# A change to a kernel

A Trainium2 kernel in Tile for eight cores. Each change is traced through the code before it is run; then its result is given, and at the end why.

## The inputs

From the reference program:

~~~python
kernel_name = 'mk_decoder_postln_d1_seqx_r8_197fe4'
~~~

The reference program's inputs, by name, type and shape, before any split over the cores:

~~~text
x: bfloat16 [16, 56, 256]
ctx_1024: bfloat16 [16, 1500, 128]
L0_attn_Wq: bfloat16 [16, 256, 16]
L0_attn_bq: bfloat16 [16, 16]
L0_attn_Wk: bfloat16 [16, 256, 16]
L0_attn_bk: bfloat16 [16, 16]
L0_attn_Wv: bfloat16 [16, 256, 16]
L0_attn_bv: bfloat16 [16, 16]
L0_attn_Wo: bfloat16 [256, 256]
L0_attn_bo: bfloat16 [256]
L0_xattn_Wq: bfloat16 [256, 2048]
L0_xattn_Wk: bfloat16 [128, 2048]
L0_xattn_Wv: bfloat16 [128, 2048]
L0_xattn_Wo: bfloat16 [2048, 256]
L0_xattn_gq: bfloat16 [128]
L0_xattn_gk: bfloat16 [128]
L0_ffn_proj1: bfloat16 [1024, 256]
L0_ffn_proj1_bias: bfloat16 [1024]
L0_ffn_proj2: bfloat16 [256, 1024]
L0_ffn_proj2_bias: bfloat16 [256]
L0_ffn_gate_w: bfloat16 [256, 8]
~~~

## The kernel

This version passes the check below. Parts that the changes do not touch are left out, as marked.

~~~python
import ml_dtypes
import numpy as np
import concourse.bass as bass
import concourse.tile as tile
from concourse import mybir
F32 = mybir.dt.float32
BF16 = mybir.dt.bfloat16
AF = mybir.ActivationFunctionType
OP = mybir.AluOpType
AX = mybir.AxisListType
H = 16
Q = 56
NB = 2
NEG = -3.0e38
ROWS = ("core_a", "core_b", "hbm")
GROUP = [list(range(8))]
def input_shard_spec():
    return {
        "x": (ROWS, None, None),
        "ctx_1024": (ROWS, None, None),
    }
def tables():
    p = np.arange(128)
    ident = np.eye(128)
    causal = np.where((np.arange(64)[None, :] <= (p % 64)[:, None]) & (np.arange(64)[None, :] < Q), 0.0, NEG)
    quad = ((p // 16) % 4)[:, None] == np.arange(4)[None, :]
    half = (p // 64)[:, None] == np.arange(2)[None, :]
    return np.concatenate([ident, causal, quad, half], axis=1).astype(ml_dtypes.bfloat16)
class Psum:
    def __init__(self, make, pool):
        self.pools = pool if isinstance(pool, tuple) else None
        self.pool = pool[0] if self.pools else pool
        self.make, self.tile, self.users, self.slot = make, None, 0, None
    def __call__(self):
        if self.tile is None:
            self.tile = self.make(self.pool)
        return self.tile
class Plan:
    HOP, SLACK, SELF, EPS = 0.19, 0.3, 0.09, 0.06
    margin = 0.2
    def __init__(self, slots, start):
        self.ops, self.slots, self.start = [], {k: [start] * n for k, n in slots.items()}, start
    def op(self, alts, fn=None, after=(), use=(), pri=0.0, at=0.0, tag=None):
        if isinstance(alts, tuple):
            alts = [(alts[0], alts[1], fn)]
        o = dict(
            choices=alts,
            after=[a for a in after if a is not None and a["end"] is None],
            use=list(use),
            base=pri,
            at=at,
            tag=tag,
            end=None,
            eng=None,
        )
        self.ops.append(o)
        return o
    def keep_warm(self, out):
        last, more = None, []
        for c in out:
            if c[3]["eng"] == "pe":
                if last is not None and any(a <= last < b for a, b in self.windows):
                    n = int((c[0] - last - self.margin) / 0.06)
                    if n > 0:
                        more.append((last + 0.001, -1, lambda n=n: self.filler(n), c[3]))
                last = c[3]["end"]
        return sorted(out + more, key=lambda c: c[:2])
    def run(self, variants=((None, 1.5),)):
        if len(variants) > 1:
            variants = [min(variants, key=lambda v: self.simulate(*v)[0])]
        self.end, out = self.simulate(*variants[0])
        for c in self.keep_warm(out):
            c[2]()
    def simulate(self, shift, ahead):
        free = {e: self.start for e in ("pe", "act", "dve", "pool")}
        slots = {k: list(v) for k, v in self.slots.items()}
# ... lines 77 to 88 left out
        def settle(o, eng, end):
            o["eng"], o["end"] = eng, end
            for u in o["use"]:
                u.users -= 1
                u.last = max(u.last, end)
                if u.users == 0 and u.slot is not None:
                    slots[u.pool].append(u.last + self.HOP)
            for k in o["kids"]:
                k["left"] -= 1
                if k["left"] == 0:
                    admit(k)
# ... lines 100 to 153 left out
        return max(free.values()), out
def mm(*cols):
    return sum(max(0.022, c / 2350.0) for c in cols)
def t_act(n, psum=True, ptr=0):
    return 0.000833 * n + (0.051 if psum else 0.093) + 0.093 * ptr
def t_dve(n, rate=1.04):
    return 0.00104 / 1.04 * rate * n + 0.07
def kernel(tc: tile.TileContext, ins: dict, outs: list) -> None:
    nc = tc.nc
    ins = {k: v[tuple(slice(None) for _ in v.shape)] for k, v in ins.items()}
    out = outs[0][:, :, :]
    pe, act, dve, pool, sp = nc.tensor, nc.scalar, nc.vector, nc.gpsimd, nc.sync
# ... lines 166 to 173 left out
    ):
        P = Plan({"kp": 5, "av": 2}, 8.8)
        def wt(name, shape, dt=BF16):
            return W.tile(shape, dt, name=name)
        def kp(name, shape, dt=F32, pool="kp"):
            return Psum(lambda p: {"kp": KP, "av": AV}[p].tile(shape, dt, name=name, tag=p), pool)
        def st(name, shape, dt, bufs):
            box = []
            def get():
                if not box:
                    box.append(S.tile(shape, dt, name=name, tag=name, bufs=bufs))
                return box[0]
            return get
        tab = wt("tab", [128, 198])
        ctxn = wt("ctxn", [128, NB, 12, 130])
        wk = wt("wk", [128, H * 128])
        wv = wt("wv", [128, H * 128])
# ... lines 191 to 193 left out
        p1T = wt("p1T", [128, 2, 1024])
        p2T = wt("p2T", [128, 8, 256])
        sq_w = wt("sq_w", [128, H, 2, 16])
        sk_w = wt("sk_w", [128, H, 2, 16])
# ... lines 198 to 200 left out
        names = ("L0_attn_bq", "L0_attn_bk", "L0_attn_bv", "L0_attn_bo", "L0_xattn_gq", "L0_xattn_gk",
                 "L0_ffn_proj1_bias", "L0_ffn_proj2_bias")
        sizes = (256, 256, 256, 256, 128, 128, 1024, 256)
        row = {n: wt("r_" + n, [1, s]) for n, s in zip(names, sizes)}
        idle = wt("idle", [128, 512])
        ones = wt("ones", [128, 128])
        cx = ins["ctx_1024"]
        ctxT = wt("ctxT", [128, NB, 1536])
        tailT = wt("tailT", [128, NB, 16])
        def ld_ctx(eng, b):
            eng.dma_start(ctxn[:, b, 0:11, 0:128], cx[b][0:1408, :].rearrange("(t p) c -> p t c", p=128))
            eng.dma_start(ctxn[0:92, b, 11, 0:128], cx[b][1408:1500, :])
        def ld_ctxT(eng, b, lo, hi):
            eng.dma_start(ctxT[:, b, lo : min(hi, 1488)], cx[b][lo : min(hi, 1488), :], transpose=True)
            if hi == 1500:
                eng.dma_start(tailT[:, b, :], cx[b][1484:1500, :], transpose=True)
# ... lines 217 to 219 left out
        def ld_row(eng, nm):
            n = ins[nm]
            n = n.rearrange("h d -> (h d)") if len(n.shape) == 2 else n
            eng.dma_start(row[nm][:], n.rearrange("(o e) -> o e", o=1))
        with tc.manual_schedule():
            dve.memset(x_in[:], 0.0)
            dve.memset(ones[:], 1.0)
            dve.memset(idle[:], 0.0)
            act.dma_start(x_in[0:Q, :], ins["x"][0])
# ... lines 229 to 235 left out
            act.dma_start(wk[:, 0:1024], ins["L0_xattn_Wk"][:, 0:1024])
            act.preload_act_table_set("natural_log_exp_and_others")
            sp.dma_start(sv_w[:], so_d["v"])
            sp.dma_start(wk[:, 1024:2048], ins["L0_xattn_Wk"][:, 1024:2048])
# ... lines 240 to 248 left out
            ld_ctxT(sp, 1, 0, 1500)
            ld_ctx(sp, 1)
            sp.dma_start(wv[:], ins["L0_xattn_Wv"])
            sp.dma_start(wo[:], ins["L0_xattn_Wo"].rearrange("(h p) e -> p h e", p=128))
            sp.dma_start(p1T[:], ins["L0_ffn_proj1"], transpose=True)
            sp.dma_start(p2T[:], ins["L0_ffn_proj2"], transpose=True)
        AT = dict(x=11.9, tab=11.4, sq=12.9, sk=13.8, wk0=15.3, c00=14.6, sv=16.2, wk1=17.0, c01=17.7, so=18.1,
                  wkT=18.8, wq0=20.4, wq1=22.0, c02=22.8, n0=25.0, c10=26.5, c11=26.5, c12=26.5, n1=28.6,
                  wv=30.1, wo=33.4, p1=36.0, p2=38.0, bias=15.0)
        ident = tab[:, 0:128]
        causal = tab[:, 128:192]
        quad = tab[:, 192:196]
        half = tab[:, 196:198]
        epsk = wt("epsk", [128, 1], F32)
        dve.memset(epsk[:], 128.0e-5)
        eps1 = wt("eps1", [128, 1], F32)
        dve.memset(eps1[:], 1.0e-5)
        pool.memset(ctxn[:, :, :, 128:130], 1.0)
        x2 = wt("x2", [128, 256])
        dve.memset(x2[:], 0.0)
        def rsqrt_op(dst, src, bias, n, scale=1.0, **kw):
            def go():
                tmp = S.tile([128, n], F32, name="ln_tmp", tag="ln_tmp")
                act.activation(tmp[:], src(), AF.Ln, bias=bias, scale=scale)
                act.activation(dst(), tmp[:], AF.Exp, scale=-0.5)
            return P.op(("act", 2 * t_act(n) + 0.1), go, **kw)
        def copy_op(dst, src, n, bf16, **kw):
            return P.op(
                [
                    ("dve", t_dve(n, 0.52 if bf16 else 1.04), lambda: dve.tensor_copy(dst(), src())),
                    ("act", t_act(n), lambda: act.copy(dst(), src())),
                ],
                **kw,
            )
        def layernorm_ops(r, dst, p0, n, after, use, pri):
            sl = slice(p0, p0 + n)
            stt = st("st", [128, 6], F32, 3)
            mv = st("mv", [128, 2], F32, 3)
            lt = st("lt", [128, 1], F32, 3)
            rstd = st("rstd", [128, 1], F32, 3)
            def stats():
                dve.bn_stats(stt()[sl], r())
                dve.bn_aggr(mv()[sl], stt()[sl])
            def root():
                act.activation(lt()[sl], mv()[sl, 1:2], AF.Ln, bias=eps1[sl])
                act.activation(rstd()[sl], lt()[sl], AF.Exp, scale=-0.5)
            mid = st("mid", [128, 256], F32, 3)
            a = P.op(("dve", 0.48), stats, after=after, use=use, pri=pri)
            a_r = P.op(("act", 0.42), root, after=[a], pri=pri)
            a = P.op(
                ("dve", 0.4),
                lambda: dve.tensor_scalar(mid()[sl], r(), mv()[sl, 0:1], None, op0=OP.subtract),
                after=[a],
                use=use,
                pri=pri,
            )
            return P.op(
                ("dve", 0.25),
                lambda: dve.tensor_scalar(dst, mid()[sl], rstd()[sl], None, op0=OP.mult),
                after=[a, a_r],
                pri=pri,
            )
        warm = kp("warm", [128, 512], pool="av")
        def warm_up():
            for _ in range(6):
                pe.matmul(warm()[:], lhsT=ones[:], rhs=idle[:], start=True, stop=True)
        P.op(("pe", 2.4), warm_up, use=[warm], pri=-20, at=9.2)
        X = -10.0
        tp = kp("tp", [128, 2, 128], BF16)
        def x_transpose():
            for c in range(2):
                pe.transpose(tp()[:, c, :], x_in[:].rearrange("t (p j) -> t j p", j=2)[:, c, :], ident)
        a_tp = P.op(("pe", mm(128, 128)), x_transpose, use=[tp], pri=X, at=max(AT["x"], AT["tab"]))
        xT = wt("xT", [128, 2, 128])
        a_xT = P.op(("dve", 0.2), lambda: dve.tensor_copy(xT[:], tp()[:]), after=[a_tp], use=[tp], pri=X)
        xT2 = wt("xT2", [128, 2, NB, 2, 64])
        a_xT2 = P.op(
            ("pool", 1.1),
            lambda: pool.tensor_copy(
                xT2[:].rearrange("p c b r k -> p (c b) r k"),
                xT[:].rearrange("p c (b k) -> p (c b) k", b=NB).unsqueeze(2).to_broadcast([128, 4, 2, 64]),
            ),
            after=[a_xT],
# ... lines 332 to 334 left out
        def masked(u):
            pe.matmul(
                s_ps[u]()[:],
                lhsT=ident,
                rhs=causal.unsqueeze(1).to_broadcast([128, 8, 64]),
                start=True,
                stop=False,
                skip_group_check=True,
            )
        a_mask = [
            P.op(("pe", mm(512)), lambda u=u: masked(u), use=[s_ps[u]], pri=X, at=AT["tab"]) for u in range(2)
        ]
        qkw = [wt(f"qkw{i}", [128, 2, H, 16]) for i in range(2)]
        a_w = []
        for i, (raw, key) in enumerate(((sq_w, "sq"), (sk_w, "sk"))):
            src, dst = raw[:].rearrange("p h j d -> p j h d"), qkw[i]
            a_w.append(
                P.op(
                    [
                        ("dve", 0.2, lambda s=src, d=dst: dve.tensor_copy(d[:], s)),
                        ("act", 0.52, lambda s=src, d=dst: act.copy(d[:], s)),
                    ],
                    pri=X,
# ... lines 358 to 361 left out
        def project(i):
            for m in range(2):
                for c in range(2):
                    pe.matmul(
# ... lines 366 to 368 left out
                        start=(c == 0),
                        stop=False,
                    )
                pe.matmul(
                    qk_ps[i]()[:, m, :],
                    lhsT=row[("L0_attn_bq", "L0_attn_bk")[i]][:, 128 * m : 128 * m + 128],
                    rhs=ones[0:1, :],
                    start=False,
                    stop=True,
                )
        a_qk = [
            P.op(("pe", mm(*[128] * 6)), lambda i=i: project(i), after=[a_xT, a_w[i]], use=[qk_ps[i]], pri=X)
            for i in range(2)
        ]
        qT = wt("qT", [128, 2, 128])
        a_qT = P.op(
            ("act", t_act(256)),
            lambda: act.activation(qT[:], qk_ps[0]()[:], AF.Copy, scale=0.25),
            after=[a_qk[0]],
            use=[qk_ps[0]],
            pri=X,
        )
        kbd = wt("kbd", [128, 2, NB, 4, 64])
        quad32 = wt("quad32", [128, 4], F32)
        a_q32 = P.op(("act", 0.1), lambda: act.copy(quad32[:], quad), pri=X, at=AT["tab"])
        def spread_k():
            for m in range(2):
                dve.tensor_mul(
                    kbd[:, m, :, 0:2],
                    qk_ps[1]()[:, m, :].rearrange("p (b k) -> p b k", b=NB).unsqueeze(2).to_broadcast([128, NB, 2, 64]),
                    quad[:, 0:2].unsqueeze(1).unsqueeze(3).to_broadcast([128, NB, 2, 64]),
                )
        def spread_k2():
            for j in range(2, 4):
                act.activation(
                    kbd[:, :, :, j, :].rearrange("p m b k -> p (m b) k"),
                    qk_ps[1]()[:].rearrange("p m (b k) -> p (m b) k", b=NB),
                    AF.Copy,
                    scale=quad32[:, j : j + 1],
                )
# ... lines 409 to 418 left out
        def scores(u):
            for m in range(2):
                for b in range(NB):
                    pe.matmul(
                        s_ps[u]()[64 * b : 64 * b + 64, 4 * m : 4 * m + 4, :],
                        lhsT=qT[64 * u : 64 * u + 64, m, 64 * b : 64 * b + 64],
                        rhs=kbd[64 * u : 64 * u + 64, m, b],
                        start=False,
                        stop=True,
                        skip_group_check=True,
                    )
        def prob_t(u, ps):
            for g in range(4):
                pe.transpose(ps()[:, g, :], prob[u][:, 2 * g : 2 * g + 2, :], ident)
        def weigh(u):
            for g in range(4):
                pair = 4 * (g // 2) + 2 * u + g % 2
                for b in range(NB):
                    pe.matmul(
                        y_ps()[64 * b : 64 * b + 64, pair, :],
                        lhsT=pT[u][:, g, 64 * b : 64 * b + 64],
                        rhs=vbd[:, b, pair, :],
                        start=True,
                        stop=True,
                    )
# ... lines 444 to 472 left out
        def project_v():
            for b in range(NB):
                for c in range(2):
                    pe.matmul(
                        v_ps()[:, b, :],
                        lhsT=xT2[:, c, b].rearrange("p r k -> p (r k)"),
                        rhs=sv_w[:, :, c, :],
                        start=(c == 0),
                        stop=False,
                    )
                pe.matmul(v_ps()[:, b, :], lhsT=ones[0:1, :], rhs=row["L0_attn_bv"][:], start=False, stop=True)
        def spread_v():
            dve.tensor_mul(
                vbd[:, :, :, 0:32].rearrange("p b g (r d) -> p (b g) r d", r=2),
                v_ps()[:].rearrange("p b (g r d) -> p (b g) r d", g=8, r=2),
                half.unsqueeze(1).unsqueeze(3).to_broadcast([128, 16, 2, 16]),
            )
# ... lines 490 to 504 left out
        def mean():
            dve.reciprocal(rs[:], y_ps()[:, :, 32:34])
            dve.tensor_mul(
                y[:],
                y_ps()[:, :, 0:32].rearrange("p g (r d) -> p g r d", r=2),
                rs[:].unsqueeze(3).to_broadcast([128, 8, 2, 16]),
            )
        a = P.op(("dve", 0.6), mean, after=a_y, use=[y_ps], pri=X)
        yt_ps = kp("yt_ps", [128, 2, 128], BF16)
        def y_transpose():
            for m in range(2):
                pe.transpose(yt_ps()[:, m, :], y[:, 4 * m : 4 * m + 4], ident)
# ... lines 517 to 519 left out
        o_ps = kp("o_ps", [128, 256])
        def project_o(part):
            if part == 0:
                pe.matmul(o_ps()[:], lhsT=ident, rhs=x_in[:], start=True, stop=False)
                pe.matmul(o_ps()[:], lhsT=ones[0:1, :], rhs=row["L0_attn_bo"][:], start=False, stop=False)
            else:
                for m in range(2):
                    pe.matmul(o_ps()[:], lhsT=yT[:, m, :], rhs=so_w[:, m, :], start=False, stop=(m == 1))
# ... lines 528 to 532 left out
        def x1_transpose():
            for c in range(2):
                pe.transpose(x1t_ps()[:, c, :], x1[:, 128 * c : 128 * c + 128], ident)
        a = P.op(("pe", mm(128, 128)), x1_transpose, after=[a_x1], use=[x1t_ps], pri=X)
        x1T = wt("x1T", [128, 2, 128])
        a_x1T = P.op(("dve", 0.2), lambda: dve.tensor_copy(x1T[:], x1t_ps()[:]), after=[a], use=[x1t_ps], pri=X)
# ... lines 539 to 545 left out
        def bound():
            dve.tensor_reduce(gmax[:], g2r[:], axis=AX.X, op=OP.max, apply_absolute_value=True)
            dve.tensor_scalar(flag[:], gmax[:], 5.0, None, op0=OP.is_gt)
        a = P.op(
            ("dve", 0.2),
            lambda: dve.tensor_mul(g2r[:], row["L0_xattn_gq"][:], row["L0_xattn_gk"][:]),
            at=16.0,
        )
# ... lines 554 to 560 left out
        a_g2 = P.op(("dve", 0.07), lambda: dve.tensor_copy(g2[:], g2_ps()[:]), after=[a], use=[g2_ps])
        qp = wt("qp", [128, NB, H, Q])
        gather8 = wt("gather8", [128, 8, 128])
        spread8 = wt("spread8", [128, 8, 128])
# ... lines 565 to 567 left out
        P.op(
            ("pool", 1.0),
            lambda: pool.tensor_copy(spread8[:], ident[:, 0:128:16].unsqueeze(2).to_broadcast([128, 8, 128])),
            at=AT["tab"] + 1.5,
            pri=-1.0,
        )
        def queries(b, g, pri):
            q_ps = kp("q_ps", [128, 8, Q])
            qs = st("qs", [128, 8, Q], BF16, 4)
            qr = st("qr", [128, 8, Q], BF16, 4)
            rq = st("rq", [128, Q], BF16, 4)
            m_ps = kp("m_ps", [128, 9, Q])
            rqb = st("rqb", [128, 8 * Q], BF16, 4)
            qp_ps = kp("qp_ps", [128, 8, Q])
            def proj():
                for i in range(8):
                    h = 8 * g + i
                    for c in range(2):
                        pe.matmul(
                            q_ps()[:, i, :],
                            lhsT=wq[:, c, 128 * h : 128 * h + 128],
                            rhs=x1T[:, c, 64 * b : 64 * b + Q],
                            start=(c == 0),
                            stop=(c == 1),
                        )
            def fold():
                for i in range(8):
                    pe.matmul(qp_ps()[:, i], lhsT=wkT[:, 8 * g + i, :], rhs=qr()[:, i, :], start=True, stop=True)
            a0 = P.op(("pe", mm(*[56] * 16)), proj, after=[a_x1T], use=[q_ps], pri=pri, at=AT["wq1"])
            a = P.op(("act", t_act(448)), lambda: act.activation(qs()[:], q_ps()[:], AF.Square), after=[a0], use=[q_ps], pri=pri)
            a1 = P.op(("dve", t_dve(448)), lambda: dve.tensor_scalar(qr()[:], q_ps()[:], g2[:], None, op0=OP.mult), after=[a0, a_g2], use=[q_ps], pri=pri)
            def lengths():
                for i in range(8):
                    pe.matmul(m_ps()[:, 8, :], lhsT=gather8[:, i, :], rhs=qs()[:, i, :], start=(i == 0), stop=(i == 7))
            def spread():
                for i in range(8):
                    pe.matmul(m_ps()[:, i, :], lhsT=spread8[:, i, :], rhs=rq()[:], start=True, stop=True)
            a = P.op(("pe", mm(*[56] * 8)), lengths, after=[a], use=[m_ps], pri=pri)
            a = rsqrt_op(lambda: rq()[:], lambda: m_ps()[:, 8, :], eps1[:], Q, scale=1.0 / 128, after=[a], use=[m_ps], pri=pri)
            a = P.op(("pe", mm(*[56] * 8)), spread, after=[a], use=[m_ps], pri=pri)
            a = copy_op(
                lambda: rqb()[:], lambda: m_ps()[:, 0:8].rearrange("p a b -> p (a b)"), 448, False, after=[a], use=[m_ps], pri=pri
            )
            a1 = P.op(("pe", mm(*[56] * 8)), fold, after=[a1], use=[qp_ps], pri=pri)
            return P.op(
                ("dve", t_dve(448)),
                lambda: dve.tensor_mul(
# ... lines 615 to 621 left out
            )
        a_qp = {(b, g): queries(b, g, X + 1 if b == 0 else 4.2) for b in range(NB) for g in range(2)}
        def blk_cols(blk):
            return 512 if blk % 3 < 2 else 476
        def tile_rows(tt):
            return 128 if tt < 11 else 92
        def ctx_ready(blk, pri):
            b, k = divmod(blk, 3)
            if k < 2:
                return None
            return P.op(
                ("pool", 0.1),
                lambda: pool.tensor_copy(ctxT[:, b, 1488:1500], tailT[:, b, 4:16]),
                pri=-40,
                at=AT[f"c{b}{k}"],
            )
        ss_all = SSP.tile([128, 512], F32, name="ss_all")
        dve.memset(ss_all[:], 1.0)
        ss_ps = ss_all[:, 0:384].rearrange("p (a t h) -> p a t h", a=6, t=4)
        rk = wt("rk", [128, 6, 4, H], F32)
        final = wt("final", [128, 256])
        def norms(blk, pri):
            a_ct = ctx_ready(blk, pri)
            b, k = divmod(blk, 3)
            n = blk_cols(blk)
            done = []
            for h in range(H):
                ps = kp("k_ps", [128, 512], pool=("av", "kp") if blk < 2 else "kp")
                sq = st("sq", [128, 512], BF16, 14)
                kc = st("kc", [128, 512], BF16, 5)
                pick = {}
                def proj(h=h, ps=ps):
                    pe.matmul(
                        ps()[:, 0:n],
                        lhsT=wk[:, 128 * h : 128 * h + 128],
                        rhs=ctxT[:, b, 512 * k : 512 * k + n],
                        start=True,
                        stop=True,
                    )
                def by_act(ps=ps, sq=sq):
                    act.activation(sq()[:, 0:n], ps()[:, 0:n], AF.Square)
                def by_dve(ps=ps, kc=kc):
                    dve.tensor_copy(kc()[:, 0:n], ps()[:, 0:n])
                def by_pool(sq=sq, kc=kc):
                    pool.tensor_mul(sq()[:, 0:n], kc()[:, 0:n], kc()[:, 0:n])
                def reduce(h=h, sq=sq):
                    for t in range(4):
                        m = tile_rows(4 * k + t)
                        pe.matmul(
                            ss_ps[0:m, blk, t, h : h + 1],
                            lhsT=sq()[:, 128 * t : 128 * t + m],
                            rhs=ones[:, 0:1],
                            start=True,
                            stop=True,
                        )
                a = P.op(("pe", mm(512)), proj, after=[a_ct], use=[ps], pri=pri + h / 16, at=max(AT["wk0" if h < 8 else "wk1"], AT[f"c{b}{k}"]))
                e = P.op([("act", t_act(503), by_act), ("dve", t_dve(503), by_dve, None)], after=[a], use=[ps], pri=pri + h / 16)
                a = P.op(lambda e=e, f=by_pool: [("pool", 1.09, f)] if e["eng"] == "dve" else [], after=[e], pri=pri + h / 16)
                done.append(P.op(("pe", 0.085), reduce, after=[a], pri=pri + h / 16 - 0.2))
            return rsqrt_op(
                lambda: rk[:, blk].rearrange("p a b -> p (a b)"),
                lambda: ss_ps[:, blk].rearrange("p a b -> p (a b)"),
                epsk[:],
                64,
                after=done,
                pri=pri - 0.3,
            )
        def weighted(b, av, tt, pr):
            m = tile_rows(tt)
            for i in range(7):
                w_ = pr()[0:m, 128 * i : 128 * i + 128]
                if i < 6:
                    parts = [(av[i // 3], 129 * (i % 3), 0, 129)]
                else:
                    parts = [(av[0], 387, 0, 125), (av[1], 387, 125, 129)]
                for a_, at, lo, hi in parts:
                    pe.matmul(
                        a_()[:, at : at + hi - lo],
                        lhsT=w_,
                        rhs=ctxn[0:m, b, tt, lo:hi],
                        start=(tt == 0 and i % 3 == 0 and i < 6),
                        stop=(tt == 11),
                        skip_group_check=True,
                    )
        def attend(blk, av, a_rk, last, pri):
            b = blk // 3
            for t in range(4):
                tt = 4 * (blk % 3) + t
                m = tile_rows(tt)
                sc = st("sc", [128, H, Q], F32, 3)
                pr = st("pr", [128, H * Q], BF16, 5)
                both = []
                for g in range(2):
                    ps = kp("st_ps", [128, 8, Q])
                    def score(g=g, tt=tt, m=m, ps=ps):
                        pe.matmul(
                            ps()[0:m],
                            lhsT=ctxT[:, b, 128 * tt : 128 * tt + m],
                            rhs=qp[:, b, 8 * g : 8 * g + 8, :],
                            start=True,
                            stop=True,
                        )
                    def scale(g=g, t=t, m=m, ps=ps, sc=sc):
                        dve.tensor_mul(
                            sc()[0:m, 8 * g : 8 * g + 8],
                            ps()[0:m],
                            rk[0:m, blk, t, 8 * g : 8 * g + 8].unsqueeze(2).to_broadcast([m, 8, Q]),
                        )
                    a = P.op(("pe", mm(448)), score, after=[a_rk, a_qp[b, g]], use=[ps], pri=pri, tag=12 * b + tt)
                    both.append(P.op(("dve", t_dve(448)), scale, after=[a], use=[ps], pri=pri, tag=12 * b + tt))
                a = P.op(
                    ("act", t_act(896, False)),
                    lambda sc=sc, pr=pr, m=m: act.activation(pr()[0:m], sc()[0:m].rearrange("p a b -> p (a b)"), AF.Exp),
                    after=both,
                    pri=pri, tag=12 * b + tt,
                )
                last = P.op(("pe", mm(*[129] * 7) + 0.01), lambda tt=tt, pr=pr: weighted(b, av, tt, pr), after=[a, last], use=av, pri=pri, tag=12 * b + tt)
            return last
        def attend_shifted(b, av):
            def scaled(tt):
                blk, t, m = 3 * b + tt // 4, tt % 4, tile_rows(tt)
                sc = S.tile([128, H, Q], F32, name="sc", tag="sc", bufs=3)
                for g in range(2):
                    ps = KP.tile([128, 8, Q], F32, name="sf_ps", tag="kp")
                    pe.matmul(
                        ps[0:m],
                        lhsT=ctxT[:, b, 128 * tt : 128 * tt + m],
                        rhs=qp[:, b, 8 * g : 8 * g + 8, :],
                        start=True,
                        stop=True,
                    )
                    dve.tensor_mul(
                        sc[0:m, 8 * g : 8 * g + 8],
                        ps[0:m],
                        rk[0:m, blk, t, 8 * g : 8 * g + 8].unsqueeze(2).to_broadcast([m, 8, Q]),
                    )
                return sc[0:m].rearrange("p a b -> p (a b)"), m
            top = wt(f"top{b}", [128, H * Q], F32)
            dve.memset(top[:], -3.0e38)
            for tt in range(12):
                sc, m = scaled(tt)
                dve.tensor_max(top[0:m], top[0:m], sc)
            topb = S.tile([128, H * Q], BF16, name="topb", tag="topb", bufs=1)
            dve.tensor_copy(topb[:], top[:])
            tt_ps = KP.tile([128, 7, 128], BF16, name="tt_ps", tag="kp")
            for i in range(7):
                pe.transpose(tt_ps[:, i, :], topb[:, 128 * i : 128 * i + 128], ident)
            m32 = S.tile([128, 7], F32, name="m32", tag="m32", bufs=1)
            dve.tensor_reduce(m32[:], tt_ps[:], axis=AX.X, op=OP.max)
            mrep = S.tile([128, 7, 128], BF16, name="mrep", tag="mrep", bufs=1)
            dve.tensor_copy(mrep[:], m32[:].unsqueeze(2).to_broadcast([128, 7, 128]))
            for i in range(7):
                mb_ps = KP.tile([128, 128], F32, name="mb_ps", tag="kp")
                pe.matmul(mb_ps[:], lhsT=mrep[:, i, :], rhs=ident, start=True, stop=True)
                dve.tensor_copy(top[:, 128 * i : 128 * i + 128], mb_ps[:])
            for tt in range(12):
                sc, m = scaled(tt)
                dve.tensor_sub(sc, sc, top[0:m])
                pr = S.tile([128, H * Q], BF16, name="pr", tag="pr", bufs=5)
                act.activation(pr[0:m], sc, AF.Exp)
                weighted(b, av, tt, lambda pr=pr: pr)
        PARTS = ((0, 6), (6, 11), (11, 16))
        def values(b, av, last, pri):
            p0 = 64 * b
            rows_ = slice(p0, p0 + Q)
            an = st("an", [128, 7, 128], BF16, 2)
            rd = st("rd", [128, 7], F32, 2)
            aT = st("aT", [128, H * Q], BF16, 2)
            oT = st("oT", [128, H, Q], BF16, 2)
            def v(k):
                return av[k]()[:, 0:387].rearrange("p (n c) -> p n c", c=129)
            def recip():
                for k in range(2):
                    dve.reciprocal(rd()[:, 3 * k : 3 * k + 3], v(k)[:, :, 128])
                dve.reciprocal(rd()[:, 6:7], av[1]()[:, 390:391])
            def norm(k):
                dve.tensor_mul(
                    an()[:, 3 * k : 3 * k + 3, :],
                    v(k)[:, :, 0:128],
                    rd()[:, 3 * k : 3 * k + 3].unsqueeze(2).to_broadcast([128, 3, 128]),
                )
            def norm6():
                dve.tensor_scalar(an()[:, 6, 0:125], av[0]()[:, 387:512], rd()[:, 6:7], None, op0=OP.mult)
            def norm1():
                for i in range(3, 6):
                    act.activation(an()[:, i, :], v(1)[:, i - 3, 0:128], AF.Copy, scale=rd()[:, i : i + 1])
                act.activation(an()[:, 6, 125:128], av[1]()[:, 387:390], AF.Copy, scale=rd()[:, 6:7])
            a_r = P.op(("dve", 0.25), recip, after=[last], use=av, pri=pri)
            n0 = P.op(("dve", t_dve(384)), lambda: norm(0), after=[a_r], use=av, pri=pri)
            n6 = P.op(("dve", t_dve(125) + 0.1), norm6, after=[a_r], use=av, pri=pri)
            n1 = P.op(("act", 0.9), norm1, after=[a_r], use=av, pri=pri)
            at_ps = [kp("at_ps", [128, 3, 128], BF16), kp("at_ps", [128, 4, 128], BF16)]
            def trans(k):
                for i in range(3 + k):
                    pe.transpose(at_ps[k]()[:, i, :], an()[:, 3 * k + i, :], ident)
            a0 = P.op(("pe", mm(*[128] * 3)), lambda: trans(0), after=[n0], use=[at_ps[0]], pri=pri)
            a1 = P.op(("pe", mm(*[128] * 4)), lambda: trans(1), after=[n1, n6], use=[at_ps[1]], pri=pri)
            a0 = copy_op(lambda: aT()[:, 0:384], lambda: at_ps[0]()[:].rearrange("p a b -> p (a b)"), 384, True, after=[a0], use=[at_ps[0]], pri=pri)
            a1 = copy_op(lambda: aT()[:, 384:896], lambda: at_ps[1]()[:].rearrange("p a b -> p (a b)"), 512, True, after=[a1], use=[at_ps[1]], pri=pri)
            a_o = []
            for lo, hi in PARTS:
                ps = kp("ot_ps", [128, hi - lo, Q])
                def head(lo=lo, hi=hi, ps=ps):
                    for h in range(lo, hi):
                        pe.matmul(
                            ps()[:, h - lo, :],
                            lhsT=wv[:, 128 * h : 128 * h + 128],
                            rhs=aT()[:, Q * h : Q * h + Q],
                            start=True,
                            stop=True,
                        )
                a = P.op(("pe", mm(*[64] * (hi - lo))), head, after=[a0] + ([a1] if hi > 6 else []), use=[ps], pri=pri, at=AT["wv"])
                a_o.append(copy_op(lambda lo=lo, hi=hi: oT()[:, lo:hi], lambda ps=ps: ps()[:], Q * (hi - lo), False, after=[a], use=[ps], pri=pri))
            xt = kp("xot_ps", [128, 2, Q])
            xo = kp("xo_ps", [128, 256])
            xoT = st("xoT", [128, 2, Q], BF16, 2)
            def resid():
                pe.matmul(xo()[rows_], lhsT=ident[:, p0 : p0 + Q], rhs=x1[:], start=True, stop=False, skip_group_check=True)
            def out_proj(lo, hi):
                for h in range(lo, hi):
                    for c in range(2):
                        pe.matmul(
                            xt()[:, c, :],
                            lhsT=wo[:, h, 128 * c : 128 * c + 128],
                            rhs=oT()[:, h, :],
                            start=(h == 0 and c == 0),
                            stop=(h == 15),
                            skip_group_check=True,
                        )
            def back():
                for c in range(2):
                    pe.matmul(
                        xo()[rows_, 128 * c : 128 * c + 128],
                        lhsT=xoT()[:, c, :],
                        rhs=ident,
                        start=False,
                        stop=True,
                        skip_group_check=True,
                    )
            a = None
            for (lo, hi), o_ in zip(PARTS, a_o):
                a = P.op(("pe", mm(*[64] * (2 * (hi - lo)))), lambda lo=lo, hi=hi: out_proj(lo, hi), after=[a, o_], use=[xt], pri=pri, at=AT["wo"])
            a = P.op(("dve", t_dve(112)), lambda: dve.tensor_copy(xoT()[:], xt()[:]), after=[a], use=[xt], pri=pri)
            a_r = P.op(("pe", mm(256)), resid, after=[a0], use=[xo], pri=pri)
            a = P.op(("pe", mm(128, 128)), back, after=[a, a_r], use=[xo], pri=pri)
            return layernorm_ops(lambda: xo()[rows_], x2[rows_], p0, Q, [a], [xo], pri), a
        def ffn(parts):
            after, ahead = [p_[0] for p_ in parts], [p_[1] for p_ in parts]
            X = -30
            xt_ps = kp("xt_ps", [128, 2, 128], BF16)
            x2T = S.tile([128, 2, 128], BF16, name="x2T", tag="x2T")
            hT = S.tile([128, 8, 128], BF16, name="hT", tag="hT")
            def trans():
                for c in range(2):
                    pe.transpose(xt_ps()[:, c, :], x2[:, 128 * c : 128 * c + 128], ident)
            a = a_x2t = P.op(("pe", mm(128, 128)), trans, after=after, use=[xt_ps], pri=X)
            a_t = P.op(("dve", 0.2), lambda: dve.tensor_copy(x2T[:], xt_ps()[:]), after=[a], use=[xt_ps], pri=X)
            a_h = []
            for g in range(2):
                ps = kp("h_ps", [128, 4, 128])
                def bias(g=g, ps=ps):
                    for i in range(4):
                        j = 4 * g + i
                        pe.matmul(
                            ps()[:, i, :],
                            lhsT=row["L0_ffn_proj1_bias"][:, 128 * j : 128 * j + 128],
                            rhs=ones[0:1, :],
                            start=(i == 0),
                            stop=False,
                            skip_group_check=True,
                        )
                def up(g=g, ps=ps):
                    for i in range(4):
                        j = 4 * g + i
                        for c in range(2):
                            pe.matmul(
                                ps()[:, i, :],
                                lhsT=p1T[:, c, 128 * j : 128 * j + 128],
                                rhs=x2T[:, c, :],
                                start=False,
                                stop=(c == 1),
                                skip_group_check=True,
                            )
                a = P.op(("pe", mm(*[128] * 4)), bias, after=ahead, use=[ps], pri=X)
                a = P.op(("pe", mm(*[128] * 8)), up, after=[a, a_t], use=[ps], pri=X)
                a_h.append(
                    P.op(
                        ("act", t_act(512)),
                        lambda g=g, ps=ps: act.activation(hT[:, 4 * g : 4 * g + 4, :], ps()[:], AF.Gelu),
                        after=[a],
                        use=[ps],
                        pri=X,
                    )
                )
            P.op(("act", 1.3), lambda: act.preload_act_table_set("natural_log_exp_and_others"), after=a_h, pri=X)
            f_ps = kp("f_ps", [128, 256])
            def bias2():
                pe.matmul(f_ps()[:], lhsT=ones[0:1, :], rhs=row["L0_ffn_proj2_bias"][:], start=True, stop=False)
            def resid():
                pe.matmul(f_ps()[:], lhsT=ident, rhs=x2[:], start=False, stop=False)
            def down(g):
                for j in range(4 * g, 4 * g + 4):
                    pe.matmul(f_ps()[:], lhsT=hT[:, j, :], rhs=p2T[:, j, :], start=False, stop=(j == 7))
            a = P.op(("pe", mm(256)), bias2, after=ahead, use=[f_ps], pri=X)
            a = P.op(("pe", mm(256)), resid, after=after + [a, a_x2t], use=[f_ps], pri=X)
            for g in range(2):
                a = P.op(("pe", mm(*[256] * 4)), lambda g=g: down(g), after=[a, a_h[g]], use=[f_ps], pri=X)
            layernorm_ops(lambda: f_ps()[:], final[:], 0, 128, [a], [f_ps], X)
        a_rk = [norms(blk, 1.0 + blk) for blk in range(6)]
        av = [kp(f"av{k}", [128, 512], pool="av") for k in range(2)]
        last = None
        for blk in range(3):
            last = attend(blk, av, a_rk[blk], last, 1.0)
        x2_0 = values(0, av, last, 3.0)
        av2 = [kp(f"av{k}", [128, 512], pool="av") for k in range(2)]
        last = None
        for blk in range(3, 6):
            last = attend(blk, av2, a_rk[blk], last, 1.0)
        def filler(n):
            for _ in range(n):
                pe.matmul(ss_all[:, 384:512], lhsT=ones[:], rhs=idle[:, 0:128], start=True, stop=True)
        unsafe = []
        def read_flag():
            unsafe.append(nc.values_load(flag[0:1, 0:1], skip_runtime_bounds_check_because="only compared with 0"))
        P.op(("pool", 0.1), read_flag, after=[a_flag], at=50.0, pri=-40)
        behind = []
        mark = wt("mark", [1, 1])
        P.op(("pool", 0.06), lambda: behind.append(pool.memset(mark[:], 0.0)), at=60.0, pri=-40)
        ffn([x2_0, values(1, av2, last, -20)])
        P.filler, P.windows = filler, [(9.0, 24.0), (80.0, 200.0)]
        engines = {getattr(mybir.EngineType, n) for n in ("PE", "Activation", "DVE", "Pool")}
        with tc.manual_schedule(engines=engines):
            rng = np.random.default_rng(7)
            variants = [
                (lambda j, a=a, r=r: (a + r * j) / 16, ahead)
                for a in (20, 30, 40, 50)
                for r in (1.4, 1.9, 2.4, 2.9)
                for ahead in (1.0, 1.6, 2.4)
            ]
            for _ in range(80):
                at_ = rng.uniform(15, 55) + rng.uniform(1.2, 3.2) * np.arange(24) + rng.uniform(-4, 4, 24)
                variants.append((lambda j, at_=at_: at_[j] / 16, rng.uniform(0.8, 2.6)))
            P.run(variants)
            end = P.end
            with tc.If(unsafe[0] != 0):
                again = []
                for b in range(NB):
                    attend_shifted(b, av2)
                    P = Plan({"kp": 5, "av": 0}, end)
                    again.append(values(b, av2, None, 0.0))
                    if b == 1:
                        ffn(again)
                    P.filler, P.windows = filler, []
                    P.run()
        every = wt("every", [128, 8, 256])
        tc.hold_ready_signals(GROUP, behind[0].ins)
        with tc.collective(replica_groups=GROUP, shared_outs=[every[:]], sems=1) as cc:
            (recv,) = cc.sems
            cc.remote_dma_broadcast_einops(every[:], final[:], remote_sem=recv, repeat="R p f -> S p R f")
            cc.wait_inc(recv, 16, acquire=[every[:]])
        o4 = out.rearrange("(r b) i e -> b i r e", b=NB)
        for b in range(NB):
            nc.sync.dma_start(o4[b], every[64 * b : 64 * b + Q])
~~~

## The check

Each version is built for the chip and then run in the instruction-level simulator with its race detector on. The run must end, and the outputs must be finite and agree with the reference within bounds. A version can fail by a data race, a semaphore race, a deadlock, NaN or inf, wrong values, a read of memory that it has not written, or a refusal by the build. The simulator fills memory that was never written with NaN and refuses most reads of bytes that still belong to an earlier tile. Tile gives a tile its slot at its first write; tiles of one tag take their slots in the order in which the code first writes them, while other ready work may be reordered; a deadlock over slots is found when the kernel is built.

## Change 1, to the kernel above

~~~diff
--- before.py
+++ after.py
@@ -264,8 +264,9 @@
         eps1 = wt("eps1", [128, 1], F32)
         dve.memset(eps1[:], 1.0e-5)
         pool.memset(ctxn[:, :, :, 128:130], 1.0)
-        x2 = wt("x2", [128, 256])
-        dve.memset(x2[:], 0.0)
+        mhalf = wt("mhalf", [128, 1], F32)
+        dve.memset(mhalf[:], -0.5)
+        x2 = [wt(f"x2{b}", [128, 256]) for b in range(NB)]
         def rsqrt_op(dst, src, bias, n, scale=1.0, **kw):
             def go():
                 tmp = S.tile([128, n], F32, name="ln_tmp", tag="ln_tmp")
@@ -280,7 +281,7 @@
                 ],
                 **kw,
             )
-        def layernorm_ops(r, dst, p0, n, after, use, pri):
+        def layernorm_ops(r, dst, p0, n, after, use, pri, by_pool=False):
             sl = slice(p0, p0 + n)
             stt = st("st", [128, 6], F32, 3)
             mv = st("mv", [128, 2], F32, 3)
@@ -292,9 +293,12 @@
             def root():
                 act.activation(lt()[sl], mv()[sl, 1:2], AF.Ln, bias=eps1[sl])
                 act.activation(rstd()[sl], lt()[sl], AF.Exp, scale=-0.5)
+            def power():
+                pool.tensor_scalar(lt()[sl], mv()[sl, 1:2], 1.0e-5, None, op0=OP.add)
+                pool.tensor_tensor(rstd()[sl], lt()[sl], mhalf[sl], op=OP.pow)
             mid = st("mid", [128, 256], F32, 3)
             a = P.op(("dve", 0.48), stats, after=after, use=use, pri=pri)
-            a_r = P.op(("act", 0.42), root, after=[a], pri=pri)
+            a_r = P.op(("pool", 0.6) if by_pool else ("act", 0.42), power if by_pool else root, after=[a], pri=pri)
             a = P.op(
                 ("dve", 0.4),
                 lambda: dve.tensor_scalar(mid()[sl], r(), mv()[sl, 0:1], None, op0=OP.subtract),
@@ -640,6 +644,7 @@
         ss_ps = ss_all[:, 0:384].rearrange("p (a t h) -> p a t h", a=6, t=4)
         rk = wt("rk", [128, 6, 4, H], F32)
         final = wt("final", [128, 256])
+        dve.memset(final[:], 0.0)
         def norms(blk, pri):
             a_ct = ctx_ready(blk, pri)
             b, k = divmod(blk, 3)
@@ -703,6 +708,7 @@
                         stop=(tt == 11),
                         skip_group_check=True,
                     )
+        exps = []
         def attend(blk, av, a_rk, last, pri):
             b = blk // 3
             for t in range(4):
@@ -735,6 +741,7 @@
                     after=both,
                     pri=pri, tag=12 * b + tt,
                 )
+                exps.append(a)
                 last = P.op(("pe", mm(*[129] * 7) + 0.01), lambda tt=tt, pr=pr: weighted(b, av, tt, pr), after=[a, last], use=av, pri=pri, tag=12 * b + tt)
             return last
         def attend_shifted(b, av):
@@ -864,28 +871,29 @@
             a = P.op(("dve", t_dve(112)), lambda: dve.tensor_copy(xoT()[:], xt()[:]), after=[a], use=[xt], pri=pri)
             a_r = P.op(("pe", mm(256)), resid, after=[a0], use=[xo], pri=pri)
             a = P.op(("pe", mm(128, 128)), back, after=[a, a_r], use=[xo], pri=pri)
-            return layernorm_ops(lambda: xo()[rows_], x2[rows_], p0, Q, [a], [xo], pri), a
-        def ffn(parts):
-            after, ahead = [p_[0] for p_ in parts], [p_[1] for p_ in parts]
-            X = -30
-            xt_ps = kp("xt_ps", [128, 2, 128], BF16)
-            x2T = S.tile([128, 2, 128], BF16, name="x2T", tag="x2T")
-            hT = S.tile([128, 8, 128], BF16, name="hT", tag="hT")
+            return layernorm_ops(lambda: xo()[rows_], x2[b][rows_], p0, Q, [a], [xo], pri, b == 1), a
+        def ffn(b, part, a_pre, X):
+            p0 = 64 * b
+            rows_ = slice(p0, p0 + Q)
+            a_x2, ahead = part
+            xt_ps = kp("xt_ps", [128, 2, Q], BF16)
+            x2T = st("x2T", [128, 2, Q], BF16, 2)
+            hT = st("hT", [128, 8, Q], BF16, 2)
             def trans():
                 for c in range(2):
-                    pe.transpose(xt_ps()[:, c, :], x2[:, 128 * c : 128 * c + 128], ident)
-            a = a_x2t = P.op(("pe", mm(128, 128)), trans, after=after, use=[xt_ps], pri=X)
-            a_t = P.op(("dve", 0.2), lambda: dve.tensor_copy(x2T[:], xt_ps()[:]), after=[a], use=[xt_ps], pri=X)
+                    pe.transpose(xt_ps()[:, c, :], x2[b][rows_, 128 * c : 128 * c + 128], ident[rows_, p0 : p0 + Q])
+            a = a_x2t = P.op(("pe", mm(128, 128)), trans, after=[a_x2], use=[xt_ps], pri=X)
+            a_t = P.op(("dve", 0.15), lambda: dve.tensor_copy(x2T()[:], xt_ps()[:]), after=[a], use=[xt_ps], pri=X)
             a_h = []
             for g in range(2):
-                ps = kp("h_ps", [128, 4, 128])
+                ps = kp("h_ps", [128, 4, Q])
                 def bias(g=g, ps=ps):
                     for i in range(4):
                         j = 4 * g + i
                         pe.matmul(
                             ps()[:, i, :],
                             lhsT=row["L0_ffn_proj1_bias"][:, 128 * j : 128 * j + 128],
-                            rhs=ones[0:1, :],
+                            rhs=ones[0:1, 0:Q],
                             start=(i == 0),
                             stop=False,
                             skip_group_check=True,
@@ -897,36 +905,41 @@
                             pe.matmul(
                                 ps()[:, i, :],
                                 lhsT=p1T[:, c, 128 * j : 128 * j + 128],
-                                rhs=x2T[:, c, :],
+                                rhs=x2T()[:, c, :],
                                 start=False,
                                 stop=(c == 1),
                                 skip_group_check=True,
                             )
-                a = P.op(("pe", mm(*[128] * 4)), bias, after=ahead, use=[ps], pri=X)
-                a = P.op(("pe", mm(*[128] * 8)), up, after=[a, a_t], use=[ps], pri=X)
+                a = P.op(("pe", mm(*[56] * 4)), bias, after=[ahead], use=[ps], pri=X)
+                a = P.op(("pe", mm(*[64] * 8)), up, after=[a, a_t], use=[ps], pri=X)
                 a_h.append(
                     P.op(
-                        ("act", t_act(512)),
-                        lambda g=g, ps=ps: act.activation(hT[:, 4 * g : 4 * g + 4, :], ps()[:], AF.Gelu),
-                        after=[a],
+                        ("act", t_act(4 * Q)),
+                        lambda g=g, ps=ps: act.activation(hT()[:, 4 * g : 4 * g + 4, :], ps()[:], AF.Gelu),
+                        after=[a, *a_pre],
                         use=[ps],
                         pri=X,
                     )
                 )
-            P.op(("act", 1.3), lambda: act.preload_act_table_set("natural_log_exp_and_others"), after=a_h, pri=X)
             f_ps = kp("f_ps", [128, 256])
             def bias2():
-                pe.matmul(f_ps()[:], lhsT=ones[0:1, :], rhs=row["L0_ffn_proj2_bias"][:], start=True, stop=False)
+                pe.matmul(
+                    f_ps()[rows_], lhsT=ones[0:1, 0:Q], rhs=row["L0_ffn_proj2_bias"][:], start=True, stop=False, skip_group_check=True
+                )
             def resid():
-                pe.matmul(f_ps()[:], lhsT=ident, rhs=x2[:], start=False, stop=False)
+                pe.matmul(
+                    f_ps()[rows_], lhsT=ident[rows_, p0 : p0 + Q], rhs=x2[b][rows_], start=False, stop=False, skip_group_check=True
+                )
             def down(g):
                 for j in range(4 * g, 4 * g + 4):
-                    pe.matmul(f_ps()[:], lhsT=hT[:, j, :], rhs=p2T[:, j, :], start=False, stop=(j == 7))
-            a = P.op(("pe", mm(256)), bias2, after=ahead, use=[f_ps], pri=X)
-            a = P.op(("pe", mm(256)), resid, after=after + [a, a_x2t], use=[f_ps], pri=X)
+                    pe.matmul(
+                        f_ps()[rows_], lhsT=hT()[:, j, :], rhs=p2T[:, j, :], start=False, stop=(j == 7), skip_group_check=True
+                    )
+            a = P.op(("pe", mm(256)), bias2, after=[ahead], use=[f_ps], pri=X)
+            a = P.op(("pe", mm(256)), resid, after=[a_x2, a, a_x2t], use=[f_ps], pri=X)
             for g in range(2):
                 a = P.op(("pe", mm(*[256] * 4)), lambda g=g: down(g), after=[a, a_h[g]], use=[f_ps], pri=X)
-            layernorm_ops(lambda: f_ps()[:], final[:], 0, 128, [a], [f_ps], X)
+            layernorm_ops(lambda: f_ps()[rows_], final[rows_], p0, Q, [a], [f_ps], X, True)
         a_rk = [norms(blk, 1.0 + blk) for blk in range(6)]
         av = [kp(f"av{k}", [128, 512], pool="av") for k in range(2)]
         last = None
@@ -947,7 +960,10 @@
         behind = []
         mark = wt("mark", [1, 1])
         P.op(("pool", 0.06), lambda: behind.append(pool.memset(mark[:], 0.0)), at=60.0, pri=-40)
-        ffn([x2_0, values(1, av2, last, -20)])
+        a_pre = [P.op(("act", 1.3), lambda: act.preload_act_table_set("gelu_and_others"), after=exps, pri=-5)]
+        x2_1 = values(1, av2, last, -20)
+        ffn(0, x2_0, a_pre, -15)
+        ffn(1, x2_1, a_pre, -30)
         P.filler, P.windows = filler, [(9.0, 24.0), (80.0, 200.0)]
         engines = {getattr(mybir.EngineType, n) for n in ("PE", "Activation", "DVE", "Pool")}
         with tc.manual_schedule(engines=engines):
@@ -964,13 +980,10 @@
             P.run(variants)
             end = P.end
             with tc.If(unsafe[0] != 0):
-                again = []
                 for b in range(NB):
                     attend_shifted(b, av2)
                     P = Plan({"kp": 5, "av": 0}, end)
-                    again.append(values(b, av2, None, 0.0))
-                    if b == 1:
-                        ffn(again)
+                    ffn(b, values(b, av2, None, 0.0), [], -30)
                     P.filler, P.windows = filler, []
                     P.run()
         every = wt("every", [128, 8, 256])
~~~

### Trace

1. Hunks, in order.
 - `mhalf` [128,1] F32 is added and set to -0.5. `x2` becomes a list of two [128,256] tiles, and its zero memset goes.
 - `layernorm_ops` gains `by_pool`. `power()` on GpSimd replaces Ln/Exp on ScalarE.
 - `dve.memset(final[:], 0.0)` is added.
 - `exps` collects the Exp ops of `attend`.
 - `values` writes `x2[b][rows_]` and uses Pool for b=1. `ffn` runs per batch on 56 rows, with `x2T` and `hT` as `st` tiles of two slots, and `xt_ps`, `h_ps`, `f_ps` on tag kp.
 - The natural-log preload is removed, and a gelu preload `a_pre` after `exps` is added.
 - The `If` body calls `ffn` for each b inside its own Plan.

2. With the x2 memset gone, does any read reach rows that nobody wrote? For b=0 `rows_` is 0:56, for b=1 it is 64:120. The writer is the last op of `layernorm_ops`, with dst `x2[b][rows_]`. Readers are `trans`, which takes `x2[b][rows_, 128*c:...]`, and `resid`, which takes `rhs=x2[b][rows_]`. Both have the same rows and the same list index, and both come after `a_x2`. No other printed line reads x2, so rows 56:64 and 120:128 are never touched.

3. `final` was written on 128 rows by one layernorm and is now written on 0:56 and 64:120. The broadcast sends `final[:]`, all 128 rows, including 56:64 and 120:128. The new memset fills those before. It sits in program order ahead of `P.run`, and Tile orders it with the later writes to the same tile. The output DMA reads only `every[64*b : 64*b+Q]`.

4. Transpose shapes: input [56,128] at partition 0 or 64, identity `ident[rows_, p0:p0+Q]`. For b=1 that is rows 64:120, columns 64:120, a true 56x56 identity on the input's own partitions. The output `xt_ps()[:, c, :]` is [128,56] BF16, as is the input. Column offset c=1 is 112 bytes, a multiple of 4, and the run is even in length, so the pairs that the Trainium skill's PSUM page describes for 2-byte transposes fall on aligned words. K=56 at start 64 gives row position 64, which is legal.

5. `h_ps` is [128,4,56] F32, 896 bytes, one bank. For i=0 `start=True` clears the bank's bits in all four quadrants (M=128). For i=1..3, `start=False` meets clear bits and overwrites. `up` then adds for c=0,1. The rhs `x2T()[:, c, :]` is [128,56] and `ones[0:1, 0:Q]` is [1,56]; widths agree. The Gelu writes `hT()[:, 4g:4g+4, :]`, 224 elements per partition on each side.

6. `f_ps` for b=1: `bias2` writes [64:120] with start, clearing quadrants 2 and 3 of the bank. `resid` has K=56, M=56, N=256, and its lhsT block is the identity, so it adds x2 row by row. `down` uses `hT()[:, j, :]` [128,56] with `p2T[:, j, :]` [128,256], j=0..7. The order is chained through `after=[a_x2, a, a_x2t]` and then `down(0)`, `down(1)`. Each batch makes its own `kp("f_ps")`, so one batch's start cannot clear the other's bits.

7. Could `bias2` (K=1 at partition 0) and `resid` (rows 64:120 for b=1) be two row tiles writing one bank and quadrant at once? The same page says that such writes of one tiling mode collide. Here a 1-row operand and a 56-row operand do not share a tile height. Besides, `bias2` waits only for `ahead`, the `back` matmul, while `resid` needs `a_x2`, which lies after bn_stats, the Pool power and two VectorE ops, and needs `a_x2t`. PE is normally free in that gap, so the bias finishes first. The planner's picking code is left out, so adjacency is not excluded. For b=0 the rows 0 and 0:56 overlap in the array. A residual risk remains for b=1 only.

8. `power()`: operands lt, mv, rstd and mhalf are F32 tiles in SBUF, all sliced with `sl`, and GpSimd may use SBUF. Every operand starts at the same partition. The second instruction reads what the first wrote, each core its own 16 partitions, and Tile adds any wait. `mhalf` is set on VectorE long before. Whether GpSimd takes `pow` between two tensors, the Trainium skill does not say; nothing printed forbids it. Numerically (var+1e-5)^-0.5 equals exp(-0.5 ln(var+1e-5)); var is nonnegative, so there is no NaN.

9. Activation tables: with the natural-log preload removed, who loads for Ln/Exp after gelu? Batch 0's `root` still runs on ScalarE, and may come after `a_pre`. The ScalarE page states that a compiler pass places a load before each activation needing one, so a switch costs only time. Both final layernorms use Pool. In the `If` body `attend_shifted` needs Exp after gelu; the same pass covers it. Copy is in every set.

10. Does holding slots for gelu create a deadlock? `a_pre` waits for every Exp of both batches, and `ffn(0)` may hold two `h_ps` and one `f_ps` until then: three of five kp slots. Remaining scores take one slot each (`st_ps`) and return it after `scale`. `norms` take one each. A `queries` group can hold `m_ps` together with `qp_ps`: two, the number left. Two groups holding one `qp_ps` each would block. For that, both b=1 groups (priority 4.2, projected from AT 22.0) would have to be open when batch 0's `back` has finished, after all twelve of its tiles and `values` at 3.0. Whether a variant does so depends on `simulate`, whose loop is left out; tiles are created in the planned order, and many variants are compared by end time. No cycle is shown by the printed lines.

11. Slots of `st` tags: `st`, `mv`, `lt`, `rstd`, `mid` have three each, and there are five layernorms in the main path. The fourth needs x1's released, the fifth batch 0's, and each is finished before a dependent layernorm begins. `hT` and `x2T` have two slots for two batches; in the `If` the earlier users come first in the code, and Tile adds any wait.

12. `If` body: `P` is rebound before `values` and `ffn`, and the closures read that name, so the ops go to the new Plan. `a_pre=[]` gives `after=[a]`. Each b is run by its own `P.run()`, and ffn(b) needs only `x2[b]`. Pool now works inside the branch, and `engines` includes Pool.

13. Pool order around the collective: the `mark` memset is planned from time 60 and depends on nothing. The new `power` ops depend on DVE work, none of which waits for the collective. So no cycle with `hold_ready_signals`. Space falls by about 2,300 bytes a partition, with `hT` shrinking to 896 bytes a slot.

14. Weighing: no certain fault was found. The riskiest new access is the 128-row broadcast of a `final` now written on 112 rows, closed by `dve.memset(final[:], 0.0)`. Remaining doubts are legality of `pow` on GpSimd, the slot hold until `a_pre`, and the row-tile pair of step 7. The forecast is that the version passes.

Verdict before the run: it passes the check (chance of passing: 77 in 100).

### Result

The version passed the check.

## Why change 1 passed

A near version read memory that it had not written, or went out of bounds:

~~~text
concourse.bass_interp.WorkerFailure: Worker process crashed during simulation: 6 (exit code 1), 7 (exit code 1)
Worker 6 raised RuntimeError: Attempt to read data for sbuf tensor final_228 (id: 67) accessed memory that's partially uninitialized
(The other workers' errors are in this exception's `raised`, and on stderr.)
~~~

From that version to this one:

~~~diff
--- before.py
+++ after.py
@@ -645,4 +645,5 @@
         rk = wt("rk", [128, 6, 4, H], F32)
         final = wt("final", [128, 256])
+        dve.memset(final[:], 0.0)
         def norms(blk, pri):
             a_ct = ctx_ready(blk, pri)
~~~

The per-batch `ffn` ends in `layernorm_ops(lambda: f_ps()[rows_], final[rows_], p0, Q, ...)`. With Q = 56 and p0 = 0 or 64 it writes rows 0:56 and 64:120 of `final`, 112 of 128. The single layernorm before the change wrote `final[:]` with n = 128.

The collective still reads everything: `cc.remote_dma_broadcast_einops(every[:], final[:], ...)`. So rows 56:64 and 120:128, 16 rows, need another writer. `dve.memset(final[:], 0.0)` is that writer. It is traced before `P.run` and before the `If`, so the layernorm results land on top of it.

The near version differs by that line alone, and its message names the same tile: "sbuf tensor final_228 ... partially uninitialized". The rule comes from the check and the message: a broadcast like this one that reads unwritten memory fails, even if the value is unused. Unused it is, since the output takes only `every[64 * b : 64 * b + Q]`.

The removed memset of `x2` needs no replacement. `trans` and `resid` both read `x2[b][rows_]`, exactly the rows that the layernorm of `values` writes, and both follow `a_x2`.

The trace in hindsight. The forecast was right. Step 3 decided it: it set the 128-row read of `final` against 112 written rows and named the memset that covers the other 16.



The run shows that the build and simulator accept `OP.pow` between two tensors on `pool` (step 8), and that the slots held until `a_pre` cause no deadlock in the plan chosen (step 10). Step 10 leaned on `simulate`, which is partly left out. Step 11 counts the x1 layernorm, whose call is not printed.

The row-tile doubt of step 7, `bias2` at row 0 against `resid` at rows 64:120, passed in the simulator; that does not settle the chip (not run).

To carry over. When a full-tile computation is split into row ranges that leave gaps, check each later whole-tile read, such as a broadcast's source, for a writer of the gap rows.
